# A change to a kernel

A Trainium2 kernel in raw Bass. Each change is traced through the code before it is run; then its result is given, and at the end why.

## The inputs

From the reference program:

~~~python
kernel_name = 'mk_gps_d1_gnn_r8_59c911'
~~~

The reference program's inputs, by name, type and shape:

~~~text
x: float32 [1250, 768]
src: int32 [21250]
dst: int32 [21250]
L0_gnn_norm_g: float32 [768]
L0_gnn_norm_b: float32 [768]
L0_gnn_W1: float32 [768, 768]
L0_gnn_a_src1: float32 [4, 192]
L0_gnn_a_dst1: float32 [4, 192]
L0_gnn_b1: float32 [768]
L0_gnn_W2: float32 [768, 192]
L0_gnn_a_src2: float32 [2, 96]
L0_gnn_a_dst2: float32 [2, 96]
L0_gnn_b2: float32 [192]
L0_gnn_Wu: float32 [960, 768]
L0_gnn_bu: float32 [768]
L0_mix_kqv_w: float32 [2304, 768]
L0_mix_kqv_b: float32 [2304]
L0_mix_proj_w: float32 [768, 768]
L0_mix_proj_b: float32 [768]
L0_mix_w: float32 [12, 32, 64]
L0_ffn_router_w: float32 [8, 768]
L0_ffn_w1: float32 [8, 256, 768]
L0_ffn_w2: float32 [8, 768, 256]
~~~

## The kernel

This version passes the check below. Parts that the changes do not touch are left out, as marked.

~~~python
import math
from contextlib import ExitStack
import concourse.bass as bass
from concourse import mybir
P = 128
def gps_layer(nc, x, src, dst, norm_g, norm_b, W1, a_src1, a_dst1, b1, W2, a_src2, a_dst2, b2, Wu, bu,
              kqvT, kq_b, v_b, projT, proj_b, mix_w, routerT, w1T, w2T, out):
    F32, F32R, BF16 = mybir.dt.float32, mybir.dt.float32r, mybir.dt.bfloat16
    I32, U32, U16, U8 = mybir.dt.int32, mybir.dt.uint32, mybir.dt.uint16, mybir.dt.uint8
    ALU, ACT, AX = mybir.AluOpType, mybir.ActivationFunctionType, mybir.AxisListType
    N, D = x.shape
    NT = -(-N // P)
    T = NT * P
    LAST = N - (NT - 1) * P
    KD = D // P
    HALF = D // 2
    H1, C1 = a_src1.shape
    H2, C2 = a_src2.shape
# ... lines 19 to 25 left out
    TAB = T * T
    APART = 32
    UNUSED = KW * P * APART
# ... lines 29 to 31 left out
    S2 = C2 + 2
    SO = H2 * S2
    S1 = SO + 1
    NS = 2 * H1 + 2 * H2 * H1
    WX = C1 + 2 + 2 * H2
# ... lines 37 to 41 left out
    with ctx:
# ... lines 43 to 46 left out
        before = sb("before", [P, BW])
# ... lines 48 to 55 left out
        row_t = sb("row_t", [P, D])
        row_b = sb("row_b", [P, D])
        b2_r, as2_r, ad2_r = (accb[:, i * H2 * C2:(i + 1) * H2 * C2] for i in range(3))
# ... lines 59 to 63 left out
        KD_ = sb("KD", [P, 3, P])
        gb_c = sb("gb_c", [P, 3, KD])
        eps_c, less_c = sb("eps_c", [P, 1]), sb("less_c", [P, 1])
# ... lines 67 to 69 left out
        mrow = [sb("mrow", [2 * NT, P]), srow[0:2 * NT, :]]
# ... lines 71 to 79 left out
        r10, run = sb("r10", [P, NT]), sb("run", [P, E])
        END = 229344
        BASE = END - 178560 - 8160
        def at(name, off, shape, dt=F32):
            return nc.alloc_sbuf_tensor_at(name, shape, dt, offset=BASE + off)
        EARLY = 178560
# ... lines 86 to 93 left out
        ucol = at("ucol", EARLY + 7680, [P, H1, 2, NT])
# ... lines 95 to 108 left out
        SL = [107840 + i * 2 * W6 for i in range(3)]
        w_hi = [at(f"w_hi{i}", SL[i], [P, KD, HALF], F32R) for i in range(3)]
        w_lo = [at(f"w_lo{i}", SL[i] + W6, [P, KD, HALF], F32R) for i in range(3)]
        w_raw = [at(f"w_raw{i}", SL[i] + W6, [P, KD, HALF]) for i in range(3)]
        TAIL = SL[2] + 2 * W6
# ... lines 114 to 123 left out
        cnt = [at(f"cnt{i}", SL[0] + 512 + 2560 * i if i < 7 else EARLY + 2560 * (i - 7), [P, T], U16) for i in range(NT)]
        ident_b = junk_d[:, 0:P]
        a_row = [at(f"a_row{h}", 92960 + 5120 * h if h < 3 else TAIL, [P, T]) for h in range(H1)]
# ... lines 127 to 134 left out
        pen = [at(f"pen{i}", TAIL + 5120 + 2560 * i if i < 4 else SL[2] + 2560 * (i - 4), [P, T], BF16) for i in range(NT)]
        u1_row = [at(f"u1_row{h}", 98080 if h == 0 else 10240 * (h - 1), [P, T]) for h in range(H1)]
        u2_row = [at(f"u2_row{h}", 103200 if h == 0 else 10240 * h - 5120, [P, T]) for h in range(H1)]
# ... lines 138 to 140 left out
        DE = D + EM
        wuo_hi, wuo_lo = at("wuo_hi", SL[1], [C2, 2, DE], F32R), at("wuo_lo", 98080, [C2, 2, DE], F32R)
        wuo_raw = at("wuo_raw", 98080, [C2, 2, DE])
# ... lines 144 to 146 left out
        h2_rows = h2[:, :, :, :].rearrange("p t e c -> p t (e c)")
        bias2 = row_b[:, 400:400 + SO]
        a2_row = [at(f"a2_row{h}", 5120 * h, [P, T]) for h in range(H2)]
        u1_row_b = [at(f"u1_row_b{h}", 10240 + 5120 * h, [P, T]) for h in range(H2)]
        u2_row_b = [at(f"u2_row_b{h}", 20480 + 5120 * h, [P, T]) for h in range(H2)]
# ... lines 152 to 157 left out
        NP_ = (2 * N + E * (P - 1)) // P
# ... lines 159 to 169 left out
        def small(name, shape, dt=F32):
            size = 4 if dt != BF16 else 2
            here = spare[0]
            spare[0] += -(-math.prod(shape[1:]) * size // 32) * 32
            return at(name, here, shape, dt)
        sel2, place, pick = small("sel2", [P, 2, NT, E]), small("place", [P, NT, E]), small("pick", [P, 2, NT, E])
        chosen, full_of, lower = small("chosen", [P, NT, E], BF16), small("full_of", [P, E, NT]), small("lower", [P, E, E])
        spot = small("spot", [P, NM])
        spot_i, spot_b, spot_a = (small(n, [P, NM], I32) for n in ("spot_i", "spot_b", "spot_a"))
        tiles_of, base_of, end_of, used_of = (small(n, [P, E]) for n in ("tiles_of", "base_of", "end_of", "used_of"))
# ... lines 180 to 186 stand in the diff
        ends_at = at("ends_at", 94848, [P, NP_, E])
        ygot = [at(f"ygot{i}", 120832 + 3072 * i, [P, D]) for i in range(3)]
        ygT = [at(f"ygT{i}", (181664, 105472)[i], [P, KD, P]) for i in range(2)]
        hrow = [at(f"hrow{i}", (184736, 130048)[i], [P, FI]) for i in range(2)]
        hgT = [at(f"hgT{i}", (131072, 96256)[i], [P, 2, P]) for i in range(2)]
        orow = [at(f"orow{i}", 61440 + 3072 * i, [P, D]) for i in range(3)]
# ... lines 193 to 199 left out
        s_d, m_d = dram("s_d", (2 * H1 * NT, P)), dram("m_d", (H1 * 2 * NT, P))
# ... lines 201 to 204 left out
        def sem(name):
            return ctx.enter_context(nc.semaphore(name))
        bank_full = [sem(f"bank_full{i}") for i in range(8)]
        bank_free = [sem(f"bank_free{i}") for i in range(8)]
        consts_in, edges_in, rows_in, router_in = sem("consts_in"), sem("edges_in"), sem("rows_in"), sem("router_in")
# ... lines 210 to 212 left out
        w_hi_done, w_split = sem("w_hi_done"), sem("w_split")
# ... lines 214 to 237 left out
        a_in = [sem(f"a_in{i}") for i in range(H1)]
        cnt_in = [sem(f"cnt_in{i}") for i in range(NT)]
        cnt_done, max_done = sem("cnt_done"), sem("max_done")
        m_done = sem("m_done")
        m_out = [sem(f"m_out{i}") for i in range(H1)]
        u_row_in = [sem(f"u_row_in{i}") for i in range(H1)]
        leak_done, z_done, e_done, p_done, p_used = (sem(n) for n in ("leak_done", "z_done", "e_done", "p_done", "p_used"))
        g_in, g_hi_done, g_split = sem("g_in"), sem("g_hi_done"), sem("g_split")
        mean_done, sq_done, rs3_done = sem("mean_done"), sem("sq_done"), sem("rs3_done")
        y_done, tables_done = sem("y_done"), sem("tables_done")
# ... lines 248 to 259 stand in the diff
            groups[name] = (len(order) % 8, len(order) // 8)
            order.append(name)
        reserve("keyT")
# ... lines 263 to 288 left out
        def after_q(j):
# ... lines 290 to 293 left out
            if j in (10, 14):
                return [("D", g, (j - 10) // 4) for g in range(3)]
            return []
        for j, (c, m) in enumerate(Q_MAIN):
            reserve("q", c, m)
            if j and Q_MAIN[j - 1][1] % 2 == 0:
# ... lines 300 to 307 stand in the diff
                if (hf, t) == (0, 1):
                    for g in range(3):
                        reserve("D", g, 2)
                if (hf, t) == (0, 3):
                    reserve("wb", 0)
# ... lines 313 to 315 left out
                    reserve("dot")
                if (hf, t) == (0, 8):
                    reserve("scT")
# ... lines 319 to 332 stand in the diff
        for h in range(H2):
            for c in range(3):
                reserve("aR", h, c)
# ... lines 336 to 385 left out
        def finished(eng, *name):
            b, used = groups[name]
            eng.wait_ge(bank_full[b], used + 1)
            return bank[b]
        def evacuated(eng, *name):
            b, used = groups[name]
            eng.wait_ge(bank_free[b], used + 1)
# ... lines 393 to 407 left out
        kT, qT, vT = (kqvT[:, i * D:(i + 1) * D] for i in range(3))
        LOADS = [(2, kT, 0, None), (1, kT, 1, None), (0, W1, None, None), (2, vT, None, ("b1w2",)),
                 (0, projT, None, ("wT", KD - 1, 1)), (1, qT, 0, ("k", 1, 2, KD - 1)), (2, qT, 1, ("kvt",)),
                 (0, Wu[0:D, :], 0, ("M", 2, 1)), (1, Wu[0:D, :], 1, ("q", 2, KD - 1)),
                 (2, v_d, 0, ("q", 2, KD - 1)), (1, v_d, 1, ("u", 1, NT - 1))]
        K0, WA, WV, PR, Q0, U0, A0 = 0, 2, 3, 4, 5, 7, 9
# ... lines 414 to 420 stand in the diff
        @block.sync
        def _(sp):
            sp.dma_start(src_c[:, :], src).then_inc(edges_in, 16)
            sp.dma_start(dst_c[:, :], dst).then_inc(edges_in, 16)
            def load_weights(i):
# ... lines 426 to 431 left out
                else:
                    sp.dma_start(w_raw[slot][:, :, :], view[:, :, h * HALF:(h + 1) * HALF]).then_inc(w_in[slot], 16)
# ... lines 434 to 439 left out
            def load_keys(c):
                if c >= KR:
                    sp.wait_ge(match_done, (c - KR + 1) * KC)
                sp.dma_start(keyrow[c % KR][:, :], keys[c:c + 1, :].broadcast_to([P, KC * P])).then_inc(keyrow_in[c % KR], 16)
# ... lines 444 to 452 left out
            for r, v in ((as2_r, a_src2), (ad2_r, a_dst2)):
                sp.dma_start(r, v.rearrange("(o h) c -> o (h c)", o=1).broadcast_to([P, H2 * C2])).then_inc(rows_in, 16)
# ... lines 455 to 461 left out
            for j, v in enumerate((norm_g, norm_b, b1)):
                sp.dma_start(gb_c[:, j, :], v.rearrange("o (k p) -> p (o k)", p=P),
                             allow_slow_non_contiguous=True).then_inc(consts_in, 16)
            load_keys(4)
            sp.dma_start(row_b[:, :], v_b.broadcast_to([P, D])).then_inc(rows_in, 16)
            sp.dma_start(rw_raw[:, :, 0:E], routerT.rearrange("(k p) e -> p k e", p=P)).then_inc(router_in, 16)
            for c in range(5, NCH):
                load_keys(c)
                if c == 6:
# ... lines 471 to 473 left out
                    for f in range(2):
                        for s, (k, r0, r1) in enumerate(SLOT_ROWS):
                            of_rows = slice((3 * f + k) * P + r0, (3 * f + k) * P + r1)
                            sp.dma_start(w2x[r0:r1, f, s, 0:C1], W2[of_rows, :]).then_inc(w2x_in, 16)
                            for j, v in enumerate(flat):
                                sp.dma_start(w2x[r0:r1, f, s, C1 + j:C1 + j + 1], v[of_rows, :],
                                             allow_slow_non_contiguous=True).then_inc(w2x_in, 16)
                if c == 19:
                    load_weights(Q0)
                if c == 21:
# ... lines 484 to 488 left out
                    sp.dma_start(accb[:, :], bu.broadcast_to([P, D])).then_inc(rows_in, 16)
                    sp.dma_start(row_t[:, :], proj_b.broadcast_to([P, D])).then_inc(rows_in, 16)
# ... lines 491 to 495 left out
            for i in range(2 * NT + 3):
                hf, t = divmod(i, NT)
                if i < 2 * NT:
                    if i >= UR:
                        sp.wait_ge(u_out[i % UR], 16 * (i // UR))
                    sp.dma_start(ubuf[i % UR][0:rows(t), :],
                                 x[t * P:t * P + rows(t), hf * HALF:(hf + 1) * HALF]).then_inc(u_in[i % UR], 16)
# ... lines 503 to 508 left out
            evacuated(sp, "scT")
# ... lines 510 to 512 left out
            for h in range(H1):
                sp.dma_start(a_row[h][:, :], row_of(s_d, h)).then_inc(a_in[h], 16)
            load_weights(A0 + 1)
            sp.dma_start(b2_r, b2.broadcast_to([P, H2 * C2])).then_inc(rows_in, 16)
# ... lines 517 to 522 stand in the diff
            def load_expert(w_all, w, e):
                sp.dma_start(w_all[:, e, :, :], w[e].rearrange("(k p) n -> p k n", p=P)).then_inc(f_in, 16)
            sp.wait_ge(max_done, MAX1 + 2 * NT)
            for e in range(E - 1):
                load_expert(f1_all, w1T, e)
            evacuated_all(sp, "agg2")
            load_expert(f1_all, w1T, E - 1)
            for e in range(E):
                load_expert(f2_all, w2T, e)
            for t in range(NT):
# ... lines 533 to 539 stand in the diff
            nc.gpsimd.memset(first[:, :], OFFSET).then_inc(zero_done, 1)
            for m, v in ((ident, 0.0), (ones, 1.0), (wk, 0.0), (wq, 0.0), (negk, 0.0), (negq, 0.0)):
                nc.gpsimd.memset(m[:], v).then_inc(blank_done, 1)
# ... lines 543 to 564 left out
            for i, tab in enumerate(table):
                blank = (first, zero)[i]
                view = tab.rearrange("(p a n) o -> p a (n o)", p=P, n=ZW)
                pool.dma_start(view, blank[:, :].unsqueeze(1).broadcast_to([P, view.shape[1], ZW])).then_inc(table_zeroed[i], 16)
            for c in range(NCH):
                pool.wait_ge(slots_done, c + 1)
                for i in range(2):
# ... lines 572 to 575 left out
                    for g in range(c * KC + i * KW, c * KC + (i + 1) * KW):
                        pool.indirect_dma_start(table[i], bass.IndirectOffsetOnAxis(ap=slot_ix[:, g:g + 1], axis=0),
                                                match_n[:, g:g + 1], None, compute_op=ALU.add,
                                                bounds_check=TAB + UNUSED - 1).then_inc(scattered[i], 16)
            for i in range(2):
                pool.wait_ge(scattered[i], 16 * GR // 2)
            evacuated(pool, "scT")
            pool.dma_start(s_d, srow[:, :]).then_inc(s_out, 16)
            finished(pool, "u", 0, NT - 1)
            for i in range(NT):
                r = slice(i * P, (i + 1) * P)
                pool.dma_start(cnt[i][:, :], table_rows[0][r, :]).then_inc(cnt_in[i], 16)
            for i in range(NT):
# ... lines 589 to 605 stand in the diff
            nc.gpsimd.iota(cst_i[:, 138:139], pattern=[[0, 1]], base=0, channel_multiplier=1).then_inc(tables_done, 1)
            nc.gpsimd.iota(cst_i[:, 139:139 + 2 * NT], pattern=[[0, 2], [1, NT]], base=0, channel_multiplier=0).then_inc(tables_done, 1)
            nc.gpsimd.iota(cst_i[:, 139 + 2 * NT:LT0], pattern=[[1, E]], base=0, channel_multiplier=0).then_inc(tables_done, 1)
# ... lines 609 to 622 left out
                pool.wait_ge(y_out[i], 16 * len(range(i, NT, 4)))
            def fetch_rows(a):
                if a >= 3:
# ... lines 626 to 645 stand in the diff
            for k in range(2):
                for c in range(3):
                    evacuated(eng, "uR2", k, h, c)
        def loaded(eng, i):
            eng.wait_ge(w_in[SLOT[i]], LOADED[i])
        def split_half_hi(act, i):
            loaded(act, i)
            k = SLOT[i]
            nc.scalar.activation(w_hi[k][:, :, :], w_raw[k][:, :, :], ACT.Copy).then_inc(w_hi_done, 1)
        def split_half_lo(dve, i):
            k = SLOT[i]
            dve.wait_ge(w_hi_done, SPLITS.index(i) + 1)
            nc.vector.tensor_tensor(w_lo[k][:, :, :], w_raw[k][:, :, :], w_hi[k][:, :, :].bitcast(F32),
                                    ALU.subtract).then_inc(w_split, 1)
        def split_gain_hi(act, i):
            loaded(act, i)
            for k in range(KD):
                ins = nc.scalar.activation(w_hi[SLOT[i]][:, k, :], w_raw[SLOT[i]][:, k, :], ACT.Copy, scale=gb_c[:, 0, k:k + 1])
            ins.then_inc(w_hi_done, 1)
        def split_gain_lo(dve, i):
            dve.wait_ge(w_hi_done, SPLITS.index(i) + 1)
            finished(dve, "wb", i - A0)
            for k in range(KD):
                ins = nc.vector.scalar_tensor_tensor(
                    out=w_lo[SLOT[i]][:, k, :], in0=w_raw[SLOT[i]][:, k, :], scalar=gb_c[:, 0, k:k + 1],
                    in1=w_hi[SLOT[i]][:, k, :].bitcast(F32), op0=ALU.mult, op1=ALU.subtract)
            ins.then_inc(w_split, 1)
        def split_done(eng, i):
            eng.wait_ge(w_split, SPLITS.index(i) + 1)
# ... lines 675 to 677 left out
        def _(act):
            steps = [0]
            def step(ins):
                steps[0] += 1
                ins.then_inc(act_step, 1)
                act.wait_ge(act_step, steps[0])
# ... lines 684 to 703 left out
            def k_features(hf, c, m):
# ... lines 705 to 707 left out
                nc.scalar.activation(kp[:, s // P:s // P + n, 64 * m:64 * (m + 1)],
                                     b[:, 0:64 * n].rearrange("p (t f) -> p t f", t=n), ACT.Exp,
                                     bias=lfs[:, 0:1]).then_inc(free("kf", hf, c, m), 1)
# ... lines 711 to 770 left out
            def q_features(c, g):
                s, w = CHUNKS[c]
                b = finished(act, "qf", c, g)
                nc.scalar.activation(qpT[:, g, s:s + w], b[:, 0:w], ACT.Exp, bias=lfs[:, 0:1]).then_inc(free("qf", c, g), 1)
            def d_out(g, c):
# ... lines 776 to 782 left out
                nc.scalar.activation(Dp[i % 2][:, 0:w], b[:, 0:w], ACT.Identity, bias=eps_c[:, 0:1]).then_inc(free("D", g, c), 1)
# ... lines 784 to 819 left out
            def weight_rows(hf):
# ... lines 821 to 823 left out
                nc.scalar.activation(row_t[:, s], b[:, 0:HALF], ACT.Copy).then_inc(free("wb", hf), 1)
            def h1_out(hf, t):
                b = finished(act, "h1", hf, t)
                heads = h1[:, t, 2 * hf:2 * hf + 2, 0:SO].rearrange("p h (e c) -> p h e c", e=H2)
                nc.scalar.activation(heads[:, :, :, 0:C2], b[:, 0:HALF].rearrange("p (h e c) -> p h e c", h=2, e=H2),
                                     ACT.Copy, scale=rs2[:, t:t + 1]).then_inc(free("h1", hf, t), 1)
            def mask(dt, j):
                b = finished(act, "pen", dt, j)
                nc.scalar.activation(pen[dt][:, 640 * j:640 * (j + 1)], b.bitcast(U16)[:, 0:640], ACT.Relu, scale=-BIG,
                                     bias=big[:, 0:1]).then_inc(free("pen", dt, j), 1)
# ... lines 834 to 841 left out
                    act.wait_ge(table_zeroed[0], 16), act.wait_ge(table_zeroed[1], 16)
                nc.scalar.activation(sc_row[c][:, 0:w], b[0:NS, 0:w], ACT.Copy).then_inc(free("sc", c), 1)
            act.wait_ge(rs2_done, 1)
# ... lines 845 to 869 stand in the diff
                    g = h0 * NT + i
                    if st == 0:
                        row_ready(act, h)
                    if i >= 2:
                        act.wait_ge(z_done, g - 1)
                    nc.scalar.activation(vbuf[i % 2][:, :], u2_r[h][:, :], ACT.Identity,
                                         bias=a02[:, h, st:st + 1]).then_inc(leak_done, 1)
                leak(0)
                for i in range(len(seq)):
                    h, st = seq[i]
                    if i + 1 < len(seq):
# ... lines 881 to 887 stand in the diff
            act.wait_ge(router_in, 16)
            for k in range(2):
                for m in range(2):
                    b = finished(act, "wuT", k, m)
                    nc.scalar.activation(wuoT[:, k, 3 * m:3 * m + 3, :], b[:, 0:3 * C2].rearrange("p (m c) -> p m c", m=3),
                                         ACT.Copy).then_inc(free("wuT", k, m), 1)
            b = finished(act, "wuR")
            step(nc.scalar.activation(wuo_raw[:, :, D:DE], b[0:C2, 0:2 * EM].rearrange("p (k e) -> p k e", k=2), ACT.Copy))
            nc.scalar.sem_inc(free("wuR"), 1)
            nc.scalar.activation(wuo_hi[:, :, :], wuo_raw[:, :, :], ACT.Copy).then_inc(g_hi_done, 1)
            nc.scalar.activation(lr[:, NT, :], finished(act, "rsum")[:, 0:EM], ACT.Copy).then_inc(free("rsum"), 1)
            for t in range(NT + 1):
# ... lines 900 to 909 left out
                if t == SPREAD_AT:
                    rows_out("uR2", (0,), 0, u1_row_b[0])
# ... lines 912 to 921 stand in the diff
                    act.wait_ge(sq_done, t)
                nc.scalar.activation(junk_y[:, :], x1[:, t, :], ACT.Square, bias=lgs[:, t, E:E + 1],
# ... lines 924 to 963 left out
        def _(dve):
            steps = [0]
            def step(ins):
                steps[0] += 1
                ins.then_inc(dve_step, 1)
                dve.wait_ge(dve_step, steps[0])
            def lo_part(dst_lo, src_ap, dst_hi, *name):
                dve.wait_ge(hi_done, hi_count[name])
                nc.vector.tensor_tensor(dst_lo, src_ap, dst_hi.bitcast(F32), ALU.subtract).then_inc(free(*name), 1)
# ... lines 973 to 988 left out
            def tile_stats(rows_t, t, mvt):
                nc.vector.bn_stats(stats[:, t, 0, :], rows_t[:, t, 0:HALF]).then_inc(dve_step, 1)
                nc.vector.bn_stats(stats[:, t, 1, :], rows_t[:, t, HALF:D]).then_inc(dve_step, 1)
# ... lines 992 to 996 left out
            nc.vector.memset(less_c[:, :], -float(OFFSET)).then_inc(bias_done, 1)
# ... lines 998 to 1081 left out
            for g in range(3):
                for hf in range(2):
                    i, s = 2 * g + hf, slice(hf * HALF, (hf + 1) * HALF)
                    dve.wait_ge(m_hi_done, i + 1)
                    nc.vector.tensor_tensor(M_lo[:, g, s], finished(dve, "M", g, hf)[:, 0:HALF], M_hi[:, g, s].bitcast(F32),
                                            ALU.subtract).then_inc(free("M", g, hf), 1)
            split_half_lo(dve, U0)
            for c, (s, w) in enumerate(CHUNKS):
# ... lines 1090 to 1094 left out
                for g in range(3):
                    dve.wait_ge(qn_hi_done, 3 * c + g + 1)
                    nc.vector.tensor_tensor(qn_lo[:, g, s:s + w], qpT[:, g, s:s + w], qn_hi[g][:, s:s + w].bitcast(F32),
                                            ALU.subtract).then_inc(qn_done, 1)
            dve.wait_ge(rows_in, 80)
            nc.vector.tensor_tensor(accb[:, :], accb[:, :], row_t[:, :], ALU.add).then_inc(accb_done, 1)
            dve.wait_ge(accb_done, 1)
            def u_out_tile(hf, t):
# ... lines 1103 to 1107 left out
                nc.vector.tensor_tensor(u, u, b[:, 0:HALF], ALU.add).then_inc(free("u", hf, t), 1)
            def score_columns():
# ... lines 1110 to 1118 left out
                nc.vector.tensor_scalar(a02[:, :, :], scol[:, 0:H1, :], SLOPE, None, ALU.mult).then_inc(dots_done, 1)
            for hf in range(2):
                for t in range(NT):
# ... lines 1122 to 1124 left out
                    if (hf, t) == (0, 2):
                        dve.wait_ge(wa_hi_done, 1)
                        nc.vector.tensor_tensor(wag_lo[:, :, :], wag[:, :, :], wag_hi[:, :, :].bitcast(F32),
                                                ALU.subtract).then_inc(wag_done, 1)
# ... lines 1129 to 1132 left out
                    if (hf, t) == (0, 9):
                        b = finished(dve, "scT")
                        nc.vector.tensor_copy(srow[:, :], b[0:2 * H1 * NT, 0:P]).then_inc(free("scT"), 1)
# ... lines 1136 to 1138 left out
            for e in range(H2):
                step(nc.vector.tensor_copy(h1[:, :, :, e * S2 + C2:(e + 1) * S2], of_heads[:, :, :, 2 + 2 * e:4 + 2 * e]))
            for i in range(NT):
                r = slice(i * P, (i + 1) * P)
                dve.wait_ge(cnt_in[i], 32)
                nc.vector.tensor_tensor(cnt[i][:, r], cnt[i][:, r], ident[:, :], ALU.add).then_inc(cnt_diag, 1)
            maxima = [0]
            def masked_max(pen_t, rows_a, hs, dt):
                if maxima[0]:
# ... lines 1148 to 1153 stand in the diff
                    step(ins) if h != hs[-1] else ins.then_inc(max_done, 1)
            def leaky_max(heads, h, n):
                mx, mc = mxc[:, h:h + n, :], mcol[:, h:h + n, :]
                step(nc.vector.tensor_tensor(mx, mx, scol[:, heads + h:heads + h + n, :], ALU.add))
                step(nc.vector.scalar_tensor_tensor(out=mc, in0=mx, scalar=SLOPE, in1=mx, op0=ALU.mult, op1=ALU.max))
                sc = scol[:, heads + h:heads + h + n, :]
                step(nc.vector.tensor_tensor(ucol[:, h:h + n, 0, :], sc, mc, ALU.subtract))
                nc.vector.scalar_tensor_tensor(out=ucol[:, h:h + n, 1, :], in0=sc, scalar=SLOPE, in1=mc, op0=ALU.mult,
# ... lines 1162 to 1185 stand in the diff
                    if st == NT - 1:
                        finished(dve, stage, h, nbank - 1)
                    else:
                        dve.wait_ge(p_used, (h0 + h) * (NT - 1) + st + 1)
                def scores(i):
                    h, st = seq[i]
                    g = h0 * NT + i
                    if i >= 3:
                        slot_read(i - 3)
                    if st == 0:
                        row_ready(dve, h)
                    dve.wait_ge(leak_done, g + 1)
                    nc.vector.scalar_tensor_tensor(out=pbuf[i % 3][:, :], in0=u1_r[h][:, :], scalar=scol[:, h, st:st + 1],
                                                   in1=vbuf[i % 2][:, :], op0=ALU.add, op1=ALU.max).then_inc(z_done, 1)
                def bank_out(h, i):
                    b = finished(dve, stage, h, i)
                    pv = b[:, 0:per * stride].rearrange("p (d c) -> p d c", d=per)
                    step(nc.vector.reciprocal(rec[:, 0:per], pv[:, :, chans]))
                    for d in range(per):
                        ins = nc.vector.scalar_tensor_tensor(
                            out=out_rows(h, per * i + d), in0=pv[:, d, 0:chans], scalar=rec[:, d:d + 1],
                            in1=added(h, per * i + d), op0=ALU.mult, op1=ALU.add)
                        step(ins) if d < per - 1 else ins.then_inc(free(stage, h, i), 1)
                    evacuated(dve, stage, h, i)
                soon = max(0, 2 * nbank - 8)
                out_at = {1: range(soon), 2: range(soon, (soon + nbank + 1) // 2), 3: range((soon + nbank + 1) // 2, nbank)}
                scores(0)
                for i in range(len(seq)):
                    h, st = seq[i]
                    early = h > 0 and st == 1
                    if i + 1 < len(seq) and not early:
                        scores(i + 1)
                    dve.wait_ge(e_done, h0 * NT + i + 1)
                    nc.vector.scalar_tensor_tensor(out=pbuf[i % 3][:, :], in0=pbuf[i % 3][:, :], scalar=2.0,
                                                   in1=cnt[st][:, :], op0=ALU.min, op1=ALU.mult).then_inc(p_done, 1)
                    for k in out_at.get(st, ()) if h else ():
# ... lines 1222 to 1240 stand in the diff
            step(nc.vector.memset(h2[:, :, :, C2:S2], 1.0))
            for h in range(H2):
                for c in range(3):
                    evacuated(dve, "aR", h, c)
                for dt in range(NT):
# ... lines 1246 to 1255 stand in the diff
                for hf in range(2):
                    a = x1[:, t, hf * HALF:(hf + 1) * HALF]
                    b = finished(dve, "fin", t, hf)
                    if hf:
                        step(nc.vector.tensor_tensor(lgs[:, t, :], b[:, HALF:HALF + EM], lr[:, t, :], ALU.add))
                    nc.vector.tensor_tensor(a, a, b[:, 0:HALF], ALU.add).then_inc(free("fin", t, hf), 1)
            def root_begin(tiles):
# ... lines 1263 to 1265 left out
                nc.vector.tensor_scalar(nt1[:, s], mv3[:, s, 1], 1.0 / D, EPS, ALU.mult, ALU.add).then_inc(var_done, 1)
# ... lines 1267 to 1286 left out
            nc.vector.tensor_tensor(prob[:, :, :], prob[:, :, :], over_e(r10[:, :]), ALU.subtract).then_inc(logits_done, 1)
# ... lines 1288 to 1339 left out
            nc.vector.tensor_copy(fetch[:, :], list_f[:, :]).then_inc(fetch_done, 1)
# ... lines 1341 to 1355 left out
            nc.vector.tensor_scalar(bal[:, :], b[:, 0:E], 1.0, 1.0 - 0.9, ALU.subtract, ALU.mult).then_inc(free("imp"), 1)
# ... lines 1357 to 1389 left out
            def expert_rows(a):
                if a == 0:
                    db = finished(dve, "dlist")
# ... lines 1393 to 1408 stand in the diff
                dve.wait_ge(orow_done, 2 * (a + 1))
                for hf in range(2):
                    nc.vector.sem_inc(free("S", a, hf), 1)
            for a in range(NP_ + 1):
                if a:
                    expert_rows(a - 1)
                if a < NP_:
                    turned_hidden(a)
        @block.tensor
        def _(pe):
# ... lines 1419 to 1456 left out
            def fold_weights(k):
                evacuated(pe, "wT", k, 0), evacuated(pe, "wT", k, 1)
                for hf in range(2):
# ... lines 1460 to 1462 left out
                    mm(b[:, WX:2 * WX], w1_t[k % 2][:, 3 * hf + 2, :], w2x[:, hf, 3, :], False, True).then_inc(full("V", k, hf), 1)
# ... lines 1464 to 1566 left out
            def bias_rows(hf):
# ... lines 1568 to 1572 left out
                ins.then_inc(full("wb", hf), 1)
# ... lines 1574 to 1590 left out
            def max_rows(h):
                pe.wait_ge(m_done, h + 1)
                b = take(pe, "mT", h)
                nc.tensor.transpose(b[0:2 * NT, 0:P], ucol[:, h, :, :].rearrange("p k t -> p (k t)"), ident[:, :]).then_inc(full("mT", h), 1)
            def mask_tile(dt):
                if dt == 0:
                    pe.wait_ge(cnt_diag, NT)
                    pe.wait_ge(ident_done, 1)
                for j in range(2):
                    b = take(pe, "pen", dt, j).bitcast(BF16)
                    for i in range(5):
                        ins = nc.tensor.transpose(b[:, i * P:(i + 1) * P], cnt[5 * j + i].bitcast(BF16)[:, dt * P:(dt + 1) * P],
                                                  ident_b[:, :])
                    ins.then_inc(full("pen", dt, j), 1)
            evacuated_all(pe, "M")
            for hf in range(2):
                split_done(pe, U0 + hf)
                for t in range(NT):
# ... lines 1609 to 1626 left out
                    if (hf, t) == (0, 8):
                        pe.wait_ge(dots_done, 1)
                        b = take(pe, "scT")
                        nc.tensor.transpose(b[0:2 * H1 * NT, 0:P], scol[:, :, :].rearrange("p k t -> p (k t)"),
                                            ident[:, :]).then_inc(full("scT"), 1)
            for hf in range(2):
                split_done(pe, A0 + hf)
                for t in range(NT):
                    b = take(pe, "h1", hf, t)
# ... lines 1636 to 1648 stand in the diff
                    for t in chunk_tiles(c):
                        ins = mm(b[:, t * P - s:(t + 1) * P - s], cols[:, t:t + 1].broadcast_to([P, P]), ident[:, :], True, True)
                    ins.then_inc(full(stage, *k, h, c), 1)
            def aggregate(stage, h0, heads, rhs, stride, nbank, per):
                for h in range(heads):
                    for st in range(NT):
                        pe.wait_ge(p_done, (h0 + h) * NT + st + 1)
                        score = pbuf[(h * NT + st) % 3]
                        for dt in range(NT):
# ... lines 1658 to 1663 left out
                            if st == NT - 1 and d == per - 1:
                                ins.then_inc(full(stage, h, i), 1)
# ... lines 1666 to 1691 left out
            def spread_shifts(h):
                pe.wait_ge(m_done, H1 + 1 + h)
# ... lines 1694 to 1716 left out
            pe.wait_ge(g_split, 1)
# ... lines 1718 to 1829 left out
~~~

## The check

Each version is built for the chip and then run in the instruction-level simulator with its race detector on. The run must end, and the outputs must be finite and agree with the reference within bounds. A version can fail by a data race, a semaphore race, a deadlock, NaN or inf, wrong values, a read of memory that it has not written, or a refusal by the build. The simulator fills memory that was never written with NaN and refuses most reads of bytes that still belong to an earlier tile.

## Change 1, to the kernel above

~~~diff
--- before.py
+++ after.py
@@ -180,7 +180,7 @@
         g2 = small("g2", [P, 2 * NT])
         g_part = [small(f"g_part{i}", [P, 2 * NT], BF16) for i in range(3)]
         beyond, list_f, gates, owner_f = (small(n, [P, NP_]) for n in ("beyond", "list_f", "gates", "owner_f"))
-        fetch, send = small("fetch", [P, NP_], U32), small("send", [P, NP_], U32)
+        fetch, send = small("fetch", [P, NP_], U32), at("send", 97280, [P, 2, NP_], U32)
         owner = small("owner", [P, NP_], I32)
         dm, dv, du = (small(n, [P, E]) for n in ("dm", "dv", "du"))
         outside = small("outside", [P, E], BF16)
@@ -248,12 +248,14 @@
         y_out = [sem(f"y_out{i}") for i in range(4)]
         f_in = sem("f_in")
         logits_done = sem("logits_done")
+        gain_done = sem("gain_done")
         soft_exp, prob_done, chosen_done = sem("soft_exp"), sem("prob_done"), sem("chosen_done")
         spots_done, mark_b_done, marks_done = sem("spots_done"), sem("mark_b_done"), sem("marks_done")
         fetch_done, owner_done, outside_done = sem("fetch_done"), sem("owner_done"), sem("outside_done")
         dummy_done, gate_done, send_done = sem("dummy_done"), sem("gate_done"), sem("send_done")
         got = [sem(f"got{i}") for i in range(3)]
-        orow_done, added_out = sem("orow_done"), sem("added_out")
+        orow_done = sem("orow_done")
+        added_out = [sem(f"added_out{i}") for i in range(2)]
         out_sent = sem("out_sent")
         groups, order = {}, []
         def reserve(*name):
@@ -300,8 +302,9 @@
                 reserve("qf", Q_MAIN[j - 1][0], Q_MAIN[j - 1][1] // 2)
             for name in after_q(j):
                 reserve(*name)
-        PEN_AT = [(0, 2), (0, 4), (0, 7), (0, 8), (1, 0), (1, 1), (1, 2), (1, 3), (1, 4), (1, 5)]
-        ROWS_AT = {(1, 6): 0, (1, 9): 1}
+        PEN_AT = {(0, 2): [0], (0, 3): [1], (0, 4): [2], (0, 6): [3], (1, 0): [4, 5], (1, 1): [6, 7], (1, 2): [8, 9]}
+        ROWS_AT = {(1, 5): 0, (1, 6): 1, (1, 8): 2}
+        LESS_AT = {(1, 3): [0], (1, 4): [1, 2], (1, 5): [3], (1, 6): [4, 5], (1, 7): [6], (1, 8): [7, 8], (1, 9): [9]}
         for hf in range(2):
             for t in range(NT):
                 reserve("u", hf, t)
@@ -319,14 +322,12 @@
         for hf in range(2):
             for t in range(NT):
                 reserve("h1", hf, t)
-                if (hf, t) in PEN_AT:
-                    for j in range(2):
-                        reserve("pen", PEN_AT.index((hf, t)), j)
-                if (hf, t) == (0, 6):
+                for dt in PEN_AT.get((hf, t), ()):
+                    reserve("pen", dt, 0), reserve("pen", dt, 1)
+                if (hf, t) == (0, 5):
                     reserve("wb", 1)
                 if (hf, t) in ROWS_AT:
                     reserve("mT", ROWS_AT[hf, t])
-        reserve("mT", 2), reserve("mT", 3)
         for h in range(H1):
             for i in range(5):
                 reserve("agg", h, i)
@@ -414,7 +415,7 @@
         SLOT = [slot for slot, w, h, last in LOADS]
         LOADED = [16 * SLOT[:i + 1].count(slot) for i, slot in enumerate(SLOT)]
         SPLITS = [K0, K0 + 1, Q0, Q0 + 1, U0, U0 + 1, A0, A0 + 1]
-        MAX1 = 4 + H1 * (NT - 4)
+        MAX1 = 4 + (H1 - 1) * (NT - 4)
         ROOTS = [range(6), range(6, NT)]
         K_CONST, N_CONST = 3, 7
         block = ctx.enter_context(nc.Block())
@@ -517,6 +518,9 @@
             sp.dma_start(row_b[:, 0:WX], b1w2_d.broadcast_to([P, WX])).then_inc(rows_in, 16)
             finished(sp, "agg", 0, 4)
             sp.dma_start(wuo_raw[:, :, 0:D], Wu[D:, :].rearrange("(k p) n -> p k n", p=C2)).then_inc(g_in, 16)
+            sp.wait_ge(m_done, H1)
+            sp.dma_start(m_d[2 * (H1 - 1) * NT:2 * H1 * NT, :].rearrange("(k t) p -> p k t", k=2), ucol[:, H1 - 1, :, :],
+                         allow_slow_non_contiguous=True).then_inc(m_out[H1 - 1], 16)
             finished(sp, "agg", H1 - 1, 4)
             for t in range(NT):
                 sp.dma_start(x1[:, t, :], acc_d[t * P:(t + 1) * P, :]).then_inc(x_in[t], 16)
@@ -533,7 +537,8 @@
                 evacuated(sp, "fin", t, 0), evacuated(sp, "fin", t, 1)
                 sp.dma_start(out[t * P:t * P + rows(t), :], x1[0:rows(t), t, :]).then_inc(out_sent, 16)
             sp.wait_ge(out_sent, 16 * NT)
-            sp.wait_ge(added_out, 16 * NP_)
+            for i in range(2):
+                sp.wait_ge(added_out[i], 16 * NP_)
         @block.gpsimd
         def _(pool):
             nc.gpsimd.memset(zero[:, :], 0).then_inc(zero_done, 1)
@@ -589,17 +594,30 @@
                 r = slice(i * P, (i + 1) * P)
                 pool.wait_ge(cnt_in[i], 16)
                 pool.dma_start(cnt[i][:, :], table_rows[1][r, :], accum_op=ALU.add).then_inc(cnt_in[i], 16)
+            pool.wait_ge(w_hi_done, SPLITS.index(A0 + 1) + 1)
+            finished(pool, "wb", 1)
+            i, gain = SLOT[A0 + 1], gb_c[:, 0, :].unsqueeze(2).broadcast_to([P, KD, HALF])
+            nc.gpsimd.tensor_tensor(w_raw[i][:, :, :], w_raw[i][:, :, :], gain, ALU.mult).then_inc(gain_done, 1)
+            pool.wait_ge(gain_done, 1)
+            ins = nc.gpsimd.tensor_tensor(w_lo[i][:, :, :], w_raw[i][:, :, :], w_hi[i][:, :, :].bitcast(F32), ALU.subtract)
+            ins.then_inc(w_split, 1)
             for h in range(H1):
-                evacuated(pool, "mT", h)
-                pool.dma_start(m_d[2 * h * NT:2 * (h + 1) * NT, :], mrow[h % 2][:, :]).then_inc(m_out[h], 16)
+                if h < H1 - 1:
+                    evacuated(pool, "mT", h)
+                    pool.dma_start(m_d[2 * h * NT:2 * (h + 1) * NT, :], mrow[h % 2][:, :]).then_inc(m_out[h], 16)
                 if h == 2:
                     pool.dma_start(u1_row[0][:, :], row_of(m_d, 0)).then_inc(u_row_in[0], 16)
                     pool.dma_start(u2_row[0][:, :], row_of(m_d, 1)).then_inc(u_row_in[0], 16)
-                pool.wait_ge(m_out[h], 16)
+                if h < H1 - 1:
+                    pool.wait_ge(m_out[h], 16)
             finished(pool, "h1", 1, NT - 1)
             for h in range(1, H1):
+                if h == H1 - 1:
+                    pool.wait_ge(m_out[h], 16)
                 pool.dma_start(u1_row[h][:, :], row_of(m_d, 2 * h)).then_inc(u_row_in[h], 16)
                 pool.dma_start(u2_row[h][:, :], row_of(m_d, 2 * h + 1)).then_inc(u_row_in[h], 16)
+            pool.wait_ge(g_hi_done, 1)
+            nc.gpsimd.tensor_tensor(wuo_lo[:, :, :], wuo_raw[:, :, :], wuo_hi[:, :, :].bitcast(F32), ALU.subtract).then_inc(g_split, 1)
             evacuated_all(pool, "agg2")
             nc.gpsimd.iota(cst_i[:, 0:P], pattern=[[1, P]], base=0, channel_multiplier=0).then_inc(tables_done, 1)
             nc.gpsimd.iota(cst_i[:, P:P + NT], pattern=[[P, NT]], base=0, channel_multiplier=0).then_inc(tables_done, 1)
@@ -626,20 +644,22 @@
                     finished(pool, "yT", a - 3, 0), finished(pool, "yT", a - 3, 1)
                 pool.indirect_dma_start(ygot[a % 3][:, :], None, y_d, bass.IndirectOffsetOnAxis(ap=fetch[:, a:a + 1], axis=0),
                                         bounds_check=T - 1).then_inc(got[a % 3], 16)
-            def send_rows(a):
+            half_rows = out.rearrange("n (h c) -> (n h) c", h=2)
+            def send_rows(a, hf):
                 if a == 0:
                     pool.wait_ge(send_done, 1)
                     pool.wait_ge(out_sent, 16 * NT)
                 else:
-                    pool.wait_ge(added_out, 16 * a)
-                pool.wait_ge(orow_done, 2 * (a + 1))
-                pool.indirect_dma_start(out, bass.IndirectOffsetOnAxis(ap=send[:, a:a + 1], axis=0), orow[a % 3][:, :], None,
-                                        compute_op=ALU.add, bounds_check=N - 1).then_inc(added_out, 16)
+                    pool.wait_ge(added_out[hf], 16 * a)
+                pool.wait_ge(orow_done, 2 * a + hf + 1)
+                pool.indirect_dma_start(half_rows, bass.IndirectOffsetOnAxis(ap=send[:, hf, a:a + 1], axis=0),
+                                        orow[a % 3][:, hf * HALF:(hf + 1) * HALF], None,
+                                        compute_op=ALU.add, bounds_check=2 * N - 1).then_inc(added_out[hf], 16)
             for a in range(NP_ + 3):
                 if a < NP_:
                     fetch_rows(a)
                 if a >= 3:
-                    send_rows(a - 3)
+                    send_rows(a - 3, 0), send_rows(a - 3, 1)
         def row_ready_1(eng, h):
             eng.wait_ge(u_row_in[h], 32)
         def row_ready_2(eng, h):
@@ -845,25 +865,24 @@
             for hf in range(2):
                 for t in range(NT):
                     h1_out(hf, t)
-                    if (hf, t) in PEN_AT:
-                        dt = PEN_AT.index((hf, t))
+                    for dt in PEN_AT.get((hf, t), ()):
                         if dt == 4:
                             finished(act, "h1", 0, NT - 1)
                         if dt == 0:
                             for i in range(UR):
                                 act.wait_ge(u_out[i], 16 * (2 * NT // UR))
                         mask(dt, 0), mask(dt, 1)
+                    if (hf, t) == (0, 4):
+                        split_gain_hi(act, A0 + 1)
                     if (hf, t) == (0, 5):
-                        split_gain_hi(act, A0 + 1)
-                    if (hf, t) == (0, 6):
                         weight_rows(1)
-            for i in range(NT):
-                nc.scalar.activation(cnt[i][:, :], cnt[i][:, :], ACT.Identity, bias=less_c[:, 0:1]).then_inc(cnt_done, 1)
+                    for i in LESS_AT.get((hf, t), ()):
+                        nc.scalar.activation(cnt[i][:, :], cnt[i][:, :], ACT.Identity, bias=less_c[:, 0:1]).then_inc(cnt_done, 1)
             def rows_out(stage, k, h, row):
                 for c, (s, w) in enumerate(CHUNKS):
                     b = finished(act, stage, *k, h, c)
                     nc.scalar.activation(row[:, s:s + w], b[:, 0:w], ACT.Copy).then_inc(free(stage, *k, h, c), 1)
-            def attention(h0, heads, u2_r, row_ready):
+            def attention(h0, heads, u2_r, row_ready, between):
                 seq = [(h, st) for h in range(heads) for st in range(NT)]
                 def leak(i):
                     h, st = seq[i]
@@ -881,7 +900,8 @@
                         leak(i + 1)
                     act.wait_ge(z_done, h0 * NT + i + 1)
                     nc.scalar.activation(pbuf[i % 3][:, :], pbuf[i % 3][:, :], ACT.Exp).then_inc(e_done, 1)
-            attention(0, H1, u2_row, row_ready_1)
+                    between(i)
+            attention(0, H1, u2_row, row_ready_1, lambda i: None)
             for h in range(H2):
                 rows_out("aR", (), h, a2_row[h])
             act.wait_ge(g_in, 16)
@@ -912,10 +932,11 @@
                     rows_out("uR2", (1,), 0, u2_row_b[0])
             nc.scalar.activation(lr[:, 0:NT, :], finished(act, "lr")[:, 0:NT * EM].rearrange("p (t e) -> p t e", t=NT),
                                  ACT.Copy).then_inc(free("lr"), 1)
-            rows_out("uR2", (0,), 1, u1_row_b[1])
-            rows_out("uR2", (1,), 1, u2_row_b[1])
-            act.wait_ge(max_done, MAX1 + 2 * NT)
-            attention(H1, H2, u2_row_b, row_ready_2)
+            act.wait_ge(max_done, MAX1 + NT)
+            def rows_between(i):
+                if i in (2, 3):
+                    rows_out("uR2", (i - 2,), 1, (u1_row_b, u2_row_b)[i - 2][1])
+            attention(H1, H2, u2_row_b, row_ready_2, rows_between)
             def squares(t):
                 evacuated(act, "fin", t, 0), evacuated(act, "fin", t, 1)
                 if t:
@@ -1148,6 +1169,8 @@
                     dve.wait_ge(max_done, maxima[0])
                 maxima[0] += 1
                 for h in hs:
+                    if rows_a is a_row and dt == 0:
+                        dve.wait_ge(a_in[h], 16)
                     ins = nc.vector.tensor_tensor_reduce(
                         out=junk_m[:, :], in0=rows_a[h][:, :], in1=pen_t[:, :], scale=1.0, scalar=-3e38,
                         op0=ALU.subtract, op1=ALU.max, accum_out=mxc[:, h, dt:dt + 1])
@@ -1162,24 +1185,36 @@
                                                op1=ALU.subtract).then_inc(m_done, 1)
             for dt in range(4):
                 evacuated(dve, "pen", dt, 0), evacuated(dve, "pen", dt, 1)
-                if dt == 0:
-                    for h in range(H1):
-                        dve.wait_ge(a_in[h], 16)
                 masked_max(pen[dt], a_row, range(H1), dt)
-                if dt == 1:
-                    split_gain_lo(dve, A0 + 1)
-            for h in range(H1):
-                for dt in range(4, NT):
-                    if h == 0:
-                        evacuated(dve, "pen", dt, 0), evacuated(dve, "pen", dt, 1)
-                    masked_max(pen[dt], a_row, (h,), dt)
-                dve.wait_ge(max_done, 4 + (h + 1) * (NT - 4))
-                leaky_max(H1, h, 1)
+            def max_row_out(h):
                 b = finished(dve, "mT", h)
                 if h >= 2:
                     dve.wait_ge(m_out[h - 2], 16)
                 nc.vector.tensor_copy(mrow[h % 2][:, :], b[0:2 * NT, 0:P]).then_inc(free("mT", h), 1)
-            def attention(h0, heads, row_ready, u1_r, stride, chans, out_rows, added, stage, nbank, per):
+            for dt in range(4, NT):
+                evacuated(dve, "pen", dt, 0), evacuated(dve, "pen", dt, 1)
+                masked_max(pen[dt], a_row, (0, 1), dt)
+            dve.wait_ge(max_done, NT)
+            leaky_max(H1, 0, 1), leaky_max(H1, 1, 1)
+            for dt in range(4, NT):
+                if dt == 7:
+                    max_row_out(0), max_row_out(1)
+                masked_max(pen[dt], a_row, (2,), dt)
+            dve.wait_ge(max_done, NT + NT - 4)
+            leaky_max(H1, 2, 1)
+            def between_first(i):
+                if i == 0:
+                    max_row_out(2)
+                if i == 1:
+                    bias_of_layer()
+                if i % 3 == 2 and i < 18:
+                    masked_max(pen[4 + i // 3], a_row, (3,), 4 + i // 3)
+                if i == 18:
+                    dve.wait_ge(max_done, MAX1)
+                    leaky_max(H1, 3, 1)
+            def between_second(i):
+                pass
+            def attention(h0, heads, row_ready, u1_r, stride, chans, out_rows, added, stage, nbank, per, between):
                 seq = [(h, st) for h in range(heads) for st in range(NT)]
                 def slot_read(i):
                     h, st = seq[i]
@@ -1222,19 +1257,21 @@
                         bank_out(h - 1, k)
                     if early:
                         scores(i + 1)
+                    between(i)
                 for k in range(nbank):
                     bank_out(heads - 1, k)
             dve.wait_ge(cnt_done, NT)
-            dve.wait_ge(rows_in, 112)
-            step(nc.vector.tensor_tensor(row_t[:, 0:HALF], row_t[:, 0:HALF], row_t[:, HALF:D], ALU.add))
-            step(nc.vector.tensor_tensor(row_t[:, 0:C1], row_t[:, 0:C1], row_t[:, C1:HALF], ALU.add))
-            of_layer = bias2.rearrange("p (e c) -> p e c", e=H2)
-            step(nc.vector.tensor_tensor(of_layer[:, :, 0:C2], row_t[:, 0:C1].rearrange("p (e c) -> p e c", e=H2),
-                                         row_b[:, 0:C1].rearrange("p (e c) -> p e c", e=H2), ALU.add))
-            step(nc.vector.tensor_tensor(of_layer[:, :, C2:S2], run[:, 0:2 * H2].rearrange("p (e j) -> p e j", e=H2),
-                                         row_b[:, C1 + 2:WX].rearrange("p (e j) -> p e j", e=H2), ALU.add))
+            def bias_of_layer():
+                dve.wait_ge(rows_in, 112)
+                step(nc.vector.tensor_tensor(row_t[:, 0:HALF], row_t[:, 0:HALF], row_t[:, HALF:D], ALU.add))
+                step(nc.vector.tensor_tensor(row_t[:, 0:C1], row_t[:, 0:C1], row_t[:, C1:HALF], ALU.add))
+                of_layer = bias2.rearrange("p (e c) -> p e c", e=H2)
+                step(nc.vector.tensor_tensor(of_layer[:, :, 0:C2], row_t[:, 0:C1].rearrange("p (e c) -> p e c", e=H2),
+                                             row_b[:, 0:C1].rearrange("p (e c) -> p e c", e=H2), ALU.add))
+                step(nc.vector.tensor_tensor(of_layer[:, :, C2:S2], run[:, 0:2 * H2].rearrange("p (e j) -> p e j", e=H2),
+                                             row_b[:, C1 + 2:WX].rearrange("p (e j) -> p e j", e=H2), ALU.add))
             attention(0, H1, row_ready_1, u1_row, S1, SO, lambda h, t: h2_rows[:, t, :],
-                      lambda h, t: h2_rows[:, t, :] if h else bias2, "agg", 5, 2)
+                      lambda h, t: h2_rows[:, t, :] if h else bias2, "agg", 5, 2, between_first)
             step(nc.vector.tensor_copy(scol[:, 0:2 * H2, :].rearrange("p (j e) t -> p j e t", e=H2),
                                        h2[:, :, :, C2:S2].rearrange("p t e j -> p j e t")))
             nc.vector.tensor_scalar(a02[:, 0:H2, :], scol[:, 0:H2, :], SLOPE, None, ALU.mult).then_inc(dots_done, 1)
@@ -1246,10 +1283,8 @@
                     masked_max(pen[dt], a2_row, (h,), dt)
                 dve.wait_ge(max_done, MAX1 + (1 + h) * NT)
                 leaky_max(H2, h, 1)
-            dve.wait_ge(g_hi_done, 1)
-            nc.vector.tensor_tensor(wuo_lo[:, :, :], wuo_raw[:, :, :], wuo_hi[:, :, :].bitcast(F32), ALU.subtract).then_inc(g_split, 1)
             attention(H1, H2, row_ready_2, u1_row_b, S2, C2, lambda h, t: o2[:, t, h * C2:(h + 1) * C2],
-                      lambda h, t: b2_r[:, h * C2:(h + 1) * C2], "agg2", 2, 5)
+                      lambda h, t: b2_r[:, h * C2:(h + 1) * C2], "agg2", 2, 5, between_second)
             evacuated(dve, "lr")
             def sums(t):
                 dve.wait_ge(x_in[t], 32 if t < NT - 1 else 48)
@@ -1393,16 +1428,17 @@
                     step(nc.vector.scalar_tensor_tensor(out=list_f[:, :], in0=db[:, 0:NP_], scalar=float(P), in1=list_f[:, :],
                                                         op0=ALU.mult, op1=ALU.add))
                     step(nc.vector.tensor_tensor(list_f[:, :], list_f[:, :], db[:, NP_:2 * NP_], ALU.add))
-                    nc.vector.tensor_copy(send[:, :], list_f[:, :]).then_inc(send_done, 1)
+                    step(nc.vector.tensor_scalar(send[:, 0, :], list_f[:, :], 2.0, None, ALU.mult))
+                    nc.vector.tensor_scalar(send[:, 1, :], list_f[:, :], 2.0, 1.0, ALU.mult, ALU.add).then_inc(send_done, 1)
                     nc.vector.sem_inc(free("dlist"), 1)
                     gb = finished(dve, "glist")
                     step(nc.vector.tensor_reduce(out=gates[:, :], op=ALU.add, axis=AX.X,
                                                  in_=gb[:, 0:3 * NP_].rearrange("p (i a) -> p a i", i=3)))
                     nc.vector.sem_inc(free("glist"), 1)
                     dve.wait_ge(out_sent, 16 * NT)
-                if a >= 3:
-                    dve.wait_ge(added_out, 16 * (a - 2))
                 for hf in range(2):
+                    if a >= 3:
+                        dve.wait_ge(added_out[hf], 16 * (a - 2))
                     b = finished(dve, "S", a, hf)
                     ins = nc.vector.tensor_scalar(orow[a % 3][:, hf * HALF:(hf + 1) * HALF], b[:, 0:HALF], gates[:, a:a + 1], None, ALU.mult)
                     ins.then_inc(orow_done, 1)
@@ -1636,13 +1672,12 @@
                     for k in range(KD):
                         ins = mm3(b[:, 0:HALF], xn(k, t * P, P), wt(A0 + hf, k, 0, HALF), k == 0, k == KD - 1)
                     ins.then_inc(full("h1", hf, t), 1)
-                    if (hf, t) in PEN_AT:
-                        mask_tile(PEN_AT.index((hf, t)))
-                    if (hf, t) == (0, 6):
+                    for dt in PEN_AT.get((hf, t), ()):
+                        mask_tile(dt)
+                    if (hf, t) == (0, 5):
                         bias_rows(1)
                     if (hf, t) in ROWS_AT:
                         max_rows(ROWS_AT[hf, t])
-            max_rows(2), max_rows(3)
             def spread_row(stage, k, h, cols):
                 for c, (s, w) in enumerate(CHUNKS):
                     b = take(pe, stage, *k, h, c)
~~~

### Trace

1. The diff in order.
- `send` moves to offset 97280 as [P, 2, NP_] U32.
- `gain_done` is new, and `added_out` becomes two semaphores.
- `PEN_AT` becomes a dict of lists. `ROWS_AT` gets three entries, and `LESS_AT` is new.
- Reservations: the pen groups, "wb" 1 at (0, 5), and "mT" 0..2. "mT" 3 is gone.
- `MAX1` is 4 + (H1-1)(NT-4).
- SP stores head H1-1's `ucol` to `m_d`, and its final waits change.
- Pool gets the gain/low split (`w_raw`, `w_lo`, `w_split`), a changed `m_d` loop, `wuo_lo`, and half-row sends.
- ACT has new places for masks, the `w_hi` split and the `cnt` offset. A `between` callback enters `attention`.
- DVE waits per head on `a_in`. `max_row_out` is split out, and `between_first` holds `max_row_out(2)`, the bias and head 3's maxima. `send` gets two columns, with a wait per half.
- PE follows the new tables.

2. Sizes. `reserve("mT", 2), reserve("mT", 3)` and `max_rows(2), max_rows(3)` in the old code give H1 = 4. `cnt` split as 7 and 3 tiles, and `mask_tile` with 5 + 5, give NT = 10. `MAX1` is then 22: 4 maxima over all heads, 6 for heads 0 and 1, 6 for head 2, and 6 for head 3 in `between_first` at i = 2, 5, 8, 11, 14, 17. The `max_done` waits at 10, 16 and 22 agree with those counts.

3. `send`. `hgT1` starts at 96256 and takes 2·128·4 = 1024 bytes, so it ends at 97280, exactly where `send` begins. `wuo_lo` starts at 98080, leaving 800 bytes, room for NP_ up to 100. DVE writes both columns in `expert_rows(0)`, and Pool waits for `send_done` first. The columns hold 2·row and 2·row+1, which suit the view `(n h) c` with bound 2N-1. This closes.

4. Half sends. Could two accumulates meet on the same bytes? The halves of one `a` address disjoint half rows. The next `a` of the same half waits `added_out[hf]` at 16·a, so only one increment of each semaphore is in flight. DVE's reuse of `orow` at a >= 3 waits 16·(a-2) per half, meaning sends 0..a-3 have landed. `orow_done` at 2a+hf+1 matches the DVE order. No conflict shows here.

5. Pool's split of A0+1. The old waits were `w_hi_done` and `finished "wb"`, and both are kept. The product goes in place into `w_raw`, `gain_done` is waited, then `w_lo` at the same address is written. All operands are SBUF, legal for GpSimd, which by the Trainium skill (PSUM page) may touch no PSUM. Does `w_split` now have two writers whose counts mix? PE's wait for 7 at A0 stands ahead of `bias_rows(1)` in PE program order, and Pool's increment follows that row through `finished(pool, "wb", 1)`. Only the wait for 8 can see it, so the count is sound.

6. Masks and the offset. `pen[4]` and later overlie slot 2, used by A0; `dt == 4` still waits for "h1" (0, 9). The `cnt` offset starts at (1, 3), after ACT has passed `finished` on pen 9 at (1, 2), so PE has read every `cnt` tile. PE, reserve and ACT walk the same dicts, with "wb" 1 after h1 (0, 5) in each. These places close.

7. The mT chain before attention. DVE finishes heads 0 and 1 and `leaky_max` raises `m_done` to 2. PE's `max_rows(0)` and `max_rows(1)` at (1, 5) and (1, 6) can go. DVE at dt = 7 of head 2 copies mT 0 and mT 1. Then `leaky_max(H1, 2, 1)` raises `m_done` to 3, so PE at (1, 8) transposes mT 2. DVE continues to `dve.wait_ge(cnt_done, NT)`, which ACT satisfies by (1, 9). Up to here everything advances.

8. Does mT 2 get evacuated in time? Its only `free("mT", 2)` increment is in `max_row_out(2)`. That is called only from `between_first` with `i == 0`, at the end of trip 0 of DVE's `attention` loop. Ahead of that loop stands `scores(0)`: st = 0, so `row_ready(dve, h)` runs, which is `eng.wait_ge(u_row_in[h], 32)` with h = 0. DVE therefore needs `u_row_in[0]` at 32 before trip 0 begins.

9. Who raises `u_row_in[0]`? The printed increments are Pool's two loads inside `if h == 2:` (`u1_row[0]`, `u2_row[0]`). The later loop starts at head 1. In the Pool loop at h = 2, `h < H1 - 1` is 2 < 3, true, so `evacuated(pool, "mT", h)` runs first. It waits for `bank_free[b]` to reach used+1 for mT 2's bank.

10. Can that wait be met otherwise? `bank_free[b]` gains one per group in bank order, so `used` earlier groups give only `used`. Any later group on that bank must first be taken by PE, and `take` presumably needs mT 2 freed; its body is left out. Counting from mT 2, the next use of its bank is eight groups on: h1 (1, 9), agg (0, 0..4), agg (1, 0), then agg (1, 1). That belongs to head 1 of attention, which needs DVE's `p_done`, far past `scores(0)`. So the increment has no other source.

11. Could another engine break the ring? ACT's `leak(0)` also calls `row_ready(act, 0)` and stops. PE stops in `aggregate` on `p_done`. SP waits for "agg" (0, 4) and then more. The old code ran every copy of mT before calling `attention`; moving head 2's copy into trip 0 placed it behind a wait that depends on it. The ring is DVE on `u_row_in[0]`, Pool on bank_free of mT 2, DVE again. It holds on every schedule.

12. Weighing. Nothing found ahead of this point races or is refused; the late half sends and `wuo_lo` are never reached. The forecast is a hang at the start of the first attention layer, with DVE and Pool waiting on each other.

Verdict before the run: it deadlocks (chance of passing: 3 in 100).

### Result

The version deadlocked.

~~~text
DeadlockException: Deadlock detected!
simulate(): machine quiescent with 17 timeline(s) still parked — deadlock:
  core 0 I-1195: parked on SemWait { wait: SyncWait { sync_type: semaphore, id: 109, ant_name: Some("bank_free1"), wait_mode: sem_ge_imm, wait_value: Some(26), wait_reg: None }, receive_overhead_ns: 8 }
  core 0 I-2257: parked on SemWait { wait: SyncWait { sync_type: semaphore, id: 213, ant_name: Some("u_row_in0"), wait_mode: sem_ge_imm, wait_value: Some(32), wait_reg: None }, receive_overhead_ns: 8 }
  core 0 I-4042: parked on SemWait { wait: SyncWait { sync_type: semaphore, id: 213, ant_name: Some("u_row_in0"), wait_mode: sem_ge_imm, wait_value: Some(32), wait_reg: None }, receive_overhead_ns: 11 }
[cut]
~~~

## Trying a fix

Step 11 found this ring: two `u_row_in0` waits for 32 match `row_ready_1`; `bank_free1` at 26 is likely Pool's `evacuated(pool, "mT", 2)`. The list is cut. Loading head 0's rows first, behind `m_done` 3 to protect `a_row[1]` and `a_row[2]`, keeps the late copy.

~~~diff
--- before.py
+++ after.py
@@ -603,10 +603,11 @@
             ins.then_inc(w_split, 1)
             for h in range(H1):
+                if h == 2:
+                    pool.wait_ge(m_done, h + 1)
+                    pool.dma_start(u1_row[0][:, :], row_of(m_d, 0)).then_inc(u_row_in[0], 16)
+                    pool.dma_start(u2_row[0][:, :], row_of(m_d, 1)).then_inc(u_row_in[0], 16)
                 if h < H1 - 1:
                     evacuated(pool, "mT", h)
                     pool.dma_start(m_d[2 * h * NT:2 * (h + 1) * NT, :], mrow[h % 2][:, :]).then_inc(m_out[h], 16)
-                if h == 2:
-                    pool.dma_start(u1_row[0][:, :], row_of(m_d, 0)).then_inc(u_row_in[0], 16)
-                    pool.dma_start(u2_row[0][:, :], row_of(m_d, 1)).then_inc(u_row_in[0], 16)
                 if h < H1 - 1:
                     pool.wait_ge(m_out[h], 16)
~~~

Pool has waited for `m_out[0]`, so head 0's rows are in `m_d`. The third `m_done` increment follows DVE's wait for 16 maxima, so the overwritten `a_row` bytes are no longer read. DVE can then run trip 0 and free mT 2. The remaining risk lies in what the hang hid: head 3's maxima during attention use `junk_m`, `pen` and `a_row[3]`, and some buffer placements are left out. The late half sends are also untested. Chance of passing: 77 in 100.

The patched version passed the check.

The pass confirms that head 0's row loads can precede the mT 2 wait; it also ran head 3's late maxima, the half sends and `wuo_lo` (not run on a chip). The patch cures the fault and gives up no part of the change. `m_done` at 3 also waits for head 2's `leaky_max`, slightly more than the `a_row` bytes need. Calling `max_row_out(2)` before `attention` would also cure it, but gives up the late copy.

## Why change 1 failed

The rule comes from the code: a wait may not stand ahead of the only work that lets its signal be sent. Before the change, DVE copied every mT row ahead of its `attention` call, so Pool could issue the loads under `if h == 2:` before DVE needed them. The change put the copy of mT 2 behind `scores(0)`, which waits for those loads. A chip would hang too: the Trainium skill's hang page names unsatisfiable semaphore waits as a cause (not run).

The trace in hindsight. The forecast was right, by the right cause. Steps 8 to 10 decided it. Recounted, NT = 10, `MAX1` = 22, `hgT1` ending at 97280 and the eighth later group agg (1, 1) all hold. Step 10 guessed at the body of `take`, which is left out, though the ring stands without it: agg (1, 1) on that bank needs DVE's attention. The deadlock left the half sends and the use of `wuo_lo` untested in that run; the patched version keeps both unchanged and passed. The trace named no second fault, and the patched run showed none.

To carry over. When work is moved from before a loop into one of its trips, list the waits that now stand ahead of it, and check whether the engine that satisfies them first waits for the moved work's own signal.
